# A change to a kernel

A Trainium2 kernel in raw Bass. Each change is traced through the code before it is run; then its result is given, and at the end why.

## The inputs

The reference program's inputs, by name, type and shape:

~~~text
x: float32 [3125, 256]
src: int32 [50000]
dst: int32 [50000]
edge_attr_18: float32 [50000, 18]
edge_type_16: int32 [50000]
L0_gnn_Wqkv: float32 [256, 512]
L0_gnn_bqkv: float32 [512]
L0_gnn_Wk_rpe: float32 [18, 128]
L0_gnn_bk_rpe: float32 [128]
L0_gnn_Wq_rpe: float32 [18, 128]
L0_gnn_bq_rpe: float32 [128]
L1_gnn_relvectors: float32 [16, 256]
L1_gnn_w_ih: float32 [768, 256]
L1_gnn_w_hh: float32 [768, 256]
L1_gnn_b_ih: float32 [768]
L1_gnn_b_hh: float32 [768]
~~~

## The kernel

This version passes the check below. Parts that the changes do not touch are left out, as marked.

~~~python
from contextlib import ExitStack, contextmanager
import concourse.bass as bass
import numpy as np
from concourse import mybir
ALU = mybir.AluOpType
ACT = mybir.ActivationFunctionType
AX_X = mybir.AxisListType.X
F32 = mybir.dt.float32
BF16 = mybir.dt.bfloat16
I32 = mybir.dt.int32
P = 128
N, E = 3125, 50000
DIM, H, D, RP, NREL = 256, 16, 8, 18, 16
DH = H * D
NT = -(-N // P)
NPAD = NT * P
LAST = N - (NT - 1) * P
EP, EC = 125, 400
G = 8
TWO = 2 * G
# ... lines 21 to 26 stand in the diff
REC = 24
C_ONE, C_SRC, C_DST, C_TYPE, C_RANK = 18, 19, 20, 21, 22
# ... lines 29 to 34 stand in the diff
@contextmanager
def chunks(engine, count, body):
    with engine.Fori(0, count // body) as n:
        yield engine.snap(n * body)
# ... lines 39 to 45 left out
def makers(nc, ctx, stage):
# ... lines 47 to 50 left out
    def sem(name):
        sems.append(nc.alloc_semaphore(f"{stage}_{name}"))
        return sems[-1]
    ctx.callback(give_back)
    return (lambda name, shape, dt: ctx.enter_context(nc.sbuf_tensor(f"{stage}_{name}", shape, dt)),
            lambda name, shape, dt: ctx.enter_context(nc.psum_tensor(f"{stage}_{name}", shape, dt)), sem)
class Shared:
    pass
def constants(nc, s, sb):
# ... lines 60 to 62 left out
    s.before = sb("before", [P, P], F32)
    s.after = sb("after", [P, P], F32)
    s.ident = sb("ident", [P, P], F32)
# ... lines 66 to 71 stand in the diff
        sb, pb, sem = makers(nc, ctx, "constants")
        attr = s.tab[0:EP, :, :, :].rearrange("p a b c -> p (a b c)")[:, 0:2 * EC * RP].bitcast(F32)
        ints = [sb(f"ints{k}", [EP, EC], I32) for k in range(3)]
        tmp = [sb(f"shifted{k}", [EP, EC], I32) for k in range(4)]
        keysT = [sb(f"keysT{k}", [100, E // 100], I32) for k in range(2)]
        hiTi = [sb(f"hiTi{k}", [100, E // 100], I32) for k in range(2)]
# ... lines 78 to 85 left out
        loads, loaded_attr, loadedT = sem("loads"), sem("loaded_attr"), sem("loadedT")
        iotas, filled, base_done, dve_done = sem("iotas"), sem("filled"), sem("base_done"), sem("dve_done")
        next_in, flag_step, most_turned = sem("next_in"), sem("flag_step"), sem("most_turned")
        pads, hi_out, attr_done = sem("pads"), sem("hi_out"), sem("attr_done")
        with nc.Block() as block:
# ... lines 91 to 124 left out
            def _(pe):
                pe.wait_ge(flag_step, 4)
                pe.transpose(ps_most[0:1, 0:EP], most[:, :], s.ident[0:EP, 0:EP]).then_inc(most_turned, 1)
            @block.vector
            def _(dve):
                dve.memset(following[:, EC - 1:EC], N).then_inc(flag_step, 1)
                dve.memset(pad[:, :], 0.0).then_inc(base_done, 1)
                dve.wait_ge(base_done, 1)
                dve.memset(pad[:, DIM + DH + C_SRC:DIM + DH + C_SRC + 1], -1.0).then_inc(base_done, 1)
                dve.memset(pad[:, DIM + DH + C_DST:DIM + DH + C_DST + 1], -1.0).then_inc(base_done, 1)
                dve.memset(s.ones[:, :], 1.0).then_inc(dve_done, 1)
# ... lines 136 to 141 stand in the diff
                dve.tensor_copy(s.pcol[:, :], pcol_i[:, :]).then_inc(dve_done, 1)
                dve.wait_ge(filled, 4)
                dve.tensor_copy(s.ident_b[:, :], s.ident[:, :]).then_inc(dve_done, 1)
# ... lines 145 to 151 stand in the diff
                for k in range(2):
                    dve.tensor_scalar(tmp[2 * k][:, :], ints[k][:, :], 7, None, ALU.arith_shift_right).then_inc(dve_done, 1)
                    dve.tensor_scalar(tmp[2 * k + 1][:, :], ints[k][:, :], 127, None, ALU.bitwise_and).then_inc(dve_done, 1)
                    dve.tensor_copy(s.key[k][:, :], ints[k][:, :]).then_inc(dve_done, 1)
                for k, c in enumerate((C_SRC, C_DST, C_TYPE)):
# ... lines 157 to 163 stand in the diff
                dve.tensor_reduce(most[:, :], drop[:, :], AX_X, ALU.max).then_inc(flag_step, 1)
                dve.wait_ge(most_turned, 1)
# ... lines 166 to 169 left out
                for k in range(2):
                    dve.tensor_copy(s.hi[k][:, :], tmp[2 * k][:, :]).then_inc(dve_done, 1)
                    dve.tensor_copy(s.lo[k][:, :], tmp[2 * k + 1][:, :]).then_inc(dve_done, 1)
def stage_schedule(nc, s, k):
    with ExitStack() as ctx:
        sb, pb, sem = makers(nc, ctx, f"schedule{k}")
# ... lines 176 to 184 left out
        step = sem("step")
# ... lines 186 to 188 left out
        pre, pt, pst = psum[0][0:NT, 0:2], psum[1][:, 0:J], psum[2][:, 0:J]
# ... lines 190 to 192 left out
            def _(pool):
                pool.iota(iotaj_i[:, :], pattern=[[1, J]], base=0, channel_multiplier=0).then_inc(iota_made, 1)
            @block.tensor
            def _(pe):
                pe.wait_ge(step, 6)
                pe.matmul(pre, s.after[0:NT, 0:NT], small[:, 0:2], start=True, stop=True).then_inc(sums, 1)
                pe.wait_ge(step, 15)
                pe.matmul(pt, wide[:, 0, :], gone[:, :], start=True, stop=True).then_inc(sums, 1)
                pe.matmul(pst, wide[:, 1, :], gone[:, :], start=True, stop=True).then_inc(sums, 1)
# ... lines 202 to 204 left out
                def link(ins):
                    n[0] += 1
                    ins.then_inc(step, 1)
                    dve.wait_ge(step, n[0])
# ... lines 209 to 233 left out
def stage_count_project(nc, s, io):
    K = EC // NT
    with ExitStack() as ctx:
        sb, pb, sem = makers(nc, ctx, "count")
        hist = [pb(f"hist{k}", [P, 512], F32) for k in range(2)]
        ps = pb("proj", [P, 512], F32)
        Lr = [sb(f"Lr{k}", [EP, K, P], BF16) for k in range(2)]
        Hr = [sb(f"Hr{k}", [EP, K, NT], BF16) for k in range(2)]
        zero = sb("zero", [EP, P], BF16)
        xT = s.scores_or_h[:, 0:2 * NPAD].rearrange("p (a n) -> p a n", a=2)
# ... lines 244 to 252 stand in the diff
        lo_made = [sem(f"lo_made{k}") for k in range(2)]
        hi_made = [sem(f"hi_made{k}") for k in range(2)]
        zeroed, ended, kept, loads = sem("zeroed"), sem("ended"), sem("kept"), sem("loads")
        made, scaled, copied, x_cut = sem("made"), sem("scaled"), sem("copied"), sem("x_cut")
        wa_in, wa_cut, wa_placed = sem("wa_in"), sem("wa_cut"), sem("wa_placed")
        top, mid, sub1, sub2 = sem("top"), sem("mid"), sem("sub1"), sem("sub2")
        with nc.Block() as block:
            @block.sync
            def _(sp):
                for a in range(2):
# ... lines 263 to 265 left out
                    sp.dma_start(W[:, a, DIM:DIM + DH], w[:, DH:2 * DH]).then_inc(loads, 16)
                    sp.dma_start(W[:, a, DIM + DH:], w[:, 0:DH]).then_inc(loads, 16)
                sp.dma_start(b[:, 0:DIM], io["bqkv"][:, 2 * DH:]).then_inc(loads, 16)
                sp.dma_start(b[:, DIM:DIM + DH], io["bqkv"][:, DH:2 * DH]).then_inc(loads, 16)
                sp.dma_start(b[:, DIM + DH:], io["bqkv"][:, 0:DH]).then_inc(loads, 16)
                sp.wait_ge(zeroed, 3)
                for a in range(6):
                    for c, name in enumerate("qk"):
# ... lines 274 to 283 stand in the diff
                dve.memset(xT[:, :, N:NPAD], 0.0).then_inc(zeroed, 1)
                dve.memset(Wa[:, :], 0.0).then_inc(zeroed, 1)
                dve.sem_inc(made, 1)
                dve.wait_ge(loads, 16 * 11)
                dve.wait_ge(zeroed, 2)
# ... lines 289 to 329 left out
            def _(act):
                act.sem_inc(copied, 1)
                act.sem_inc(scaled, 1)
                with act.Fori(0, NT) as t:
                    act.wait_ge(made, t + 2)
                    act.wait_ge(sub1, t + 1)
                    act.activation(full[:, 0:384], ps[:, 0:384], ACT.Copy).then_inc(copied, 1)
                    act.activation(full[:, 384:512], ps[:, 384:512], ACT.Copy, scale=SCALE).then_inc(scaled, 1)
                    act.wait_ge(copied, t + 2)
                    act.wait_ge(scaled, t + 2)
# ... lines 340 to 349 stand in the diff
                pool.sem_inc(sub2, 1)
                with pool.Fori(0, NT) as t:
                    pool.wait_ge(top, t + 1)
                    pool.wait_ge(sub2, t + 1)
                    pool.tensor_tensor(rest[:, None, :], full[:, None, :], s.tab[:, bass.ds(t, 1), 0, :], ALU.subtract).then_inc(sub1, 1)
                    pool.wait_ge(mid, t + 1)
# ... lines 356 to 364 stand in the diff
        sb, pb, sem = makers(nc, ctx, f"rank{k}")
        hist = pb("hist", [P, 512], F32)
        look = [pb(f"look{a}", [P, 512], F32) for a in range(4)]
        Lr = sb("Lr", [EP, TWO, P], BF16)
# ... lines 369 to 375 left out
        snap = sb("snap", [NT, G, P], F32)
# ... lines 377 to 380 left out
        off_made, hT_made, snapped, looked, ranked = sem("off_made"), sem("hT_made"), sem("snapped"), sem("looked"), sem("ranked")
# ... lines 382 to 384 left out
            def _(sp):
                with when(sp, flag):
                    with chunks(sp, EC, TWO) as i:
                        for half in range(2):
                            g = i + half * G
                            sp.wait_ge(compared, g + G)
                            sp.dma_start(keyb[:, half, :, :], keyT[None, bass.ds(g, G), :].to_broadcast([P, G, EP])).then_inc(key_in[half], 16)
                            sp.wait_ge(hT_made, g + G)
                            sp.dma_start(hib[:, half, :, :], s.hiT2[k][None, bass.ds(g, G), :].to_broadcast([32, G, EP])).then_inc(hi_in[half], 16)
# ... lines 394 to 450 left out
                            def prepare(q):
                                dve.tensor_scalar(Lr[:, half * G + q, :], s.iota_b[0:EP, :], s.lo[k][:, bass.ds(g + q, 1)], None,
                                                  ALU.is_equal).then_inc(lo_made, 1)
                                dve.wait_ge(looked, g + q + 1 + G)
                                dve.scalar_tensor_tensor(out=same[:, q, :], in0=keyb[0:EP, half, q, :],
                                                         scalar=s.key[k][:, bass.ds(g + q, 1)], in1=s.after[0:EP, 0:EP],
                                                         op0=ALU.is_equal, op1=ALU.mult).then_inc(compared, 1)
# ... lines 458 to 474 left out
        sb, pb, sem = makers(nc, ctx, "sort_records")
        out = [sb(f"rec_out{q}", [EP, REC], F32) for q in range(G)]
        at = sb("rec_at", [EP, G], I32)
# ... lines 478 to 481 left out
            def _(dve):
                with when(dve, flag):
                    with chunks(dve, EC, G) as i:
                        for q in range(G):
                            dve.wait_ge(scattered[q], i * 2 + 16)
                            dve.tensor_copy(out[q][:, :], s.rec[:, bass.ds(i + q, 1), :]).then_inc(copied, 1)
                            dve.tensor_copy(at[:, q:q + 1], s.place[:, bass.ds(i + q, 1)]).then_inc(idx_copied, 1)
# ... lines 489 to 505 left out
        sb, pb, sem = makers(nc, ctx, "store_records")
        stored = sem("stored")
        with nc.Block() as block:
            @block.sync
            def _(sp):
                with when(sp, flag):
                    sp.dma_start(s.recs[0:E, :].rearrange("(p c) k -> p (c k)", p=EP),
                                 s.rec[:, :, :].rearrange("p c k -> p (c k)")).then_inc(stored, 16)
                    sp.wait_ge(stored, 16)
def stage_rows(nc, s):
    with ExitStack() as ctx:
        sb, pb, sem = makers(nc, ctx, "rows")
# ... lines 518 to 521 left out
        idx = sb("idx", [P, 2, G], I32)
# ... lines 523 to 529 left out
        valid_made, idxf_made, idx_made, src_kept = sem("valid_made"), sem("idxf_made"), sem("idx_made"), sem("src_kept")
        type_kept = sem("type_kept")
        oh_made, turned, ohT_made, fetched, evicted = sem("oh_made"), sem("turned"), sem("ohT_made"), sem("fetched"), sem("evicted")
# ... lines 533 to 535 left out
            def _(sp):
                first = [sp.alloc_register(f"rows_first{q}") for q in range(G)]
                with chunks(sp, J, TWO) as i:
                    for half in range(2):
                        g = i + half * G
                        sp.load(first, s.start_of[1][0:1, bass.ds(g, G)])
                        sp.wait_ge(rec_free, g + G)
                        for q in range(G):
                            at = sp.snap(first[q], min_val=0, max_val=E)
                            sp.dma_start(rec[:, half, q, :], s.recs[bass.ds(at, P), :]).then_inc(rec_in[half], 16)
# ... lines 546 to 603 left out
                        def turned_copy(q):
                            act.wait_ge(turned, g + q + 1 + G)
                            act.activation(ohT[:, q, :], psT[q % 2][:, 0:P], ACT.Copy).then_inc(ohT_made, 1)
# ... lines 607 to 632 left out
def stage_scores(nc, s, io):
    AHEAD = 2
    with ExitStack() as ctx:
        sb, pb, sem = makers(nc, ctx, "scores")
        psT = [pb(f"psT{a}", [P, 2 * 512], BF16) for a in range(4)]
        psQ = [pb(f"psQ{a}", [P, 512], F32) for a in range(4)]
# ... lines 639 to 642 left out
        turnedT = sb("turnedT", [P, G, 2 * P], BF16)
# ... lines 644 to 648 left out
        oh_made, turned, copied, fetched, keyed = sem("oh_made"), sem("turned"), sem("copied"), sem("fetched"), sem("keyed")
        multiplied, summed, cleared = sem("multiplied"), sem("summed"), sem("cleared")
        with nc.Block() as block:
            @block.sync
            def _(sp):
                first = [sp.alloc_register(f"score_first{q}") for q in range(G)]
                with chunks(sp, J, FOUR) as i:
                    for group in range(4):
                        g, half = i + group * G, group % 2
                        sp.load(first, s.start_of[0][0:1, bass.ds(g, G)])
                        sp.wait_ge(keyed, g + G)
                        for q in range(G):
                            at = sp.snap(first[q], min_val=0, max_val=E)
                            sp.dma_start(km[:, group, q, :], s.rows[bass.ds(at, P), DIM:ROW]).then_inc(km_in[group], 16)
# ... lines 663 to 721 left out
            def _(pe):
# ... lines 723 to 733 left out
                with chunks(pe, J, FOUR) as i:
                    for group in range(4):
                        g, half = i + group * G, group % 2
                        pe.load(tile, s.tile_of[0][0:1, bass.ds(g, G)])
                        for q in range(G):
# ... lines 739 to 741 left out
                                turn(g + G, 1 - half, q + AHEAD - G)
# ... lines 743 to 749 stand in the diff
                                last = pe.matmul(psQ[q // 2][:, at:at + DH], turnedT[:, q, 0:P],
                                                 s.tab[:, bass.ds(t, 1), a, DIM + DH:], start=False, stop=(a == 2),
                                                 skip_group_check=True)
                            last.then_inc(fetched, 1)
            @block.scalar
            def _(act):
                act.sem_inc(copied, 4)
                with chunks(act, J, G) as g:
                    for q in range(G):
                        act.wait_ge(turned, g + q + 1 + TWO)
                        act.wait_ge(fetched, g + q + 1)
                        act.activation(turnedT[:, q, :], psT[q % 4][:, 0:2 * P], ACT.Copy).then_inc(copied, 1)
NG = J // G
def stage_softmax(nc, s):
    L = NG * P
    with ExitStack() as ctx:
        sb, pb, sem = makers(nc, ctx, "softmax")
# ... lines 767 to 785 left out
        step, handed, pe_step, masked, key_rows = sem("step"), sem("handed"), sem("pe_step"), sem("masked"), sem("key_rows")
# ... lines 787 to 795 left out
                def link(ins):
                    n[0] += 1
                    ins.then_inc(step, 1)
                    dve.wait_ge(step, n[0])
# ... lines 800 to 924 left out
        sb, pb, sem = makers(nc, ctx, "attend")
# ... lines 926 to 930 left out
        weighted, copied, oh_made, summed, added, zeroed = (sem("weighted"), sem("copied"), sem("oh_made"),
                                                            sem("summed"), sem("added"), sem("zeroed"))
# ... lines 933 to 958 left out
            def _(act):
                with chunks(act, J, FOUR) as i:
                    for group in range(4):
                        g, half = i + group * G, group % 2
                        act.wait_ge(summed, g + G)
                        act.activation(msg[:, half, :, DIM:UW], s.score[:, bass.ds(g, G), :], ACT.Copy).then_inc(copied, G)
# ... lines 965 to 1000 left out
def stage_norm(nc, s, io):
    with ExitStack() as ctx:
        sb, pb, sem = makers(nc, ctx, "norm")
# ... lines 1004 to 1006 left out
        stats = sb("stats", [P, NT, 6], F32)
        mv = sb("mv", [P, NT, 2], F32)
        std = sb("std", [P, NT], F32)
        rstd = sb("rstd", [P, NT], F32)
        x_in, step, normed, rooted, stored = sem("x_in"), sem("step"), sem("normed"), sem("rooted"), sem("stored")
        full = NT - 1
        with nc.Block() as block:
            @block.sync
            def _(sp):
                sp.wait_ge(step, 1)
                sp.dma_start(x[:, 0:full, :], io["x"][0:full * P, :].rearrange("(t p) f -> p t f", p=P)).then_inc(x_in, 16)
                sp.dma_start(x[0:LAST, full, :], io["x"][full * P:N, :]).then_inc(x_in, 16)
                sp.wait_ge(normed, NT)
                sp.dma_start(s.h_dram[0:full * P, :].rearrange("(t p) f -> p t f", p=P), s.h[:, 0:full, :]).then_inc(stored, 16)
                sp.dma_start(s.h_dram[full * P:N, :], s.h[0:LAST, full, :]).then_inc(stored, 16)
                sp.wait_ge(stored, 32)
            @block.scalar
            def _(act):
                act.wait_ge(step, 5)
                act.activation(std[:, :], mv[:, :, 1], ACT.Sqrt, bias=s.eps[:, 0:1]).then_inc(rooted, 1)
            @block.vector
            def _(dve):
                n = [0]
                def link(ins):
                    n[0] += 1
                    ins.then_inc(step, 1)
                    dve.wait_ge(step, n[0])
# ... lines 1034 to 1036 left out
                for t in range(NT):
                    ins = dve.tensor_tensor(s.h[:, t, :].rearrange("p (h d) -> p h d", h=H),
# ... lines 1039 to 1046 left out
                for t in range(NT):
                    dve.bn_stats(stats[:, t, :], s.h[:, t, :]).then_inc(s.sum_made, 1)
                dve.wait_ge(s.sum_made, 2 * NT)
                for t in range(NT):
                    ins = dve.bn_aggr(mv[:, t, :], stats[:, t, :])
                    if t == NT - 1:
                        link(ins)
                dve.wait_ge(rooted, 1)
                link(dve.reciprocal(rstd[:, :], std[:, :]))
# ... lines 1056 to 1072 stand in the diff
                    for group in range(4):
                        g, half = i + group * G, group % 2
                        pool.wait_ge(idx_made, g + G)
                        pool.sem_inc(s.pool_passed, 1)
                        for q in range(G):
                            pool.wait_ge(summed, g + q + 1)
                            pool.sem_inc(s.pool_passed, 1)
                            pool.indirect_dma_start(
                                out=nbr[half * G + q][:, 0:DIM], out_offset=None, in_=s.h_dram,
                                in_offset=bass.IndirectOffsetOnAxis(ap=idx[:, group, q:q + 1], axis=0)
                            ).then_inc(gathered[half * G + q], 16)
# ... lines 1084 to 1092 stand in the diff
                            pe.wait_ge(gathered[half * G + q], i + 16 + 16 * (group // 2))
                            pe.wait_ge(added, g + q + 1)
                            pe.matmul(ps[q % 4][:, 0:LW], oh[:, half, q, :], nbr[half * G + q][:, :], start=True,
# ... lines 1096 to 1106 stand in the diff
                dve.sem_inc(added, 4)
# ... lines 1108 to 1114 stand in the diff
                                      ALU.is_equal).then_inc(oh_made, 1)
                    dve.tensor_scalar(nbr[slot * G + q][:, DIM:LW], s.iota[:, 0:NREL],
# ... lines 1117 to 1119 left out
                with chunks(dve, J, TWO) as i:
                    for half in range(2):
                        g = i + half * G
                        dve.load(tile, s.tile_of[1][0:1, bass.ds(g, G)])
                        for q in range(G):
                            onehot(g + G, 1 - half, q)
                            t = dve.snap(tile[q], min_val=0, max_val=NT - 1)
                            dve.wait_ge(summed, g + q + 1 + TWO)
                            dve.wait_ge(added, g + q + 4)
# ... lines 1129 to 1134 stand in the diff
        psX = [pb(f"psX{a}", [P, 512], F32) for a in range(2)]
# ... lines 1136 to 1189 stand in the diff
                                  start=True, stop=False)
# ... lines 1191 to 1270 stand in the diff
    s.rows = dram("rows", (EPAD, ROW), F32)
    s.recs = dram("recs", (EPAD, REC), F32)
    s.h_dram = dram("h_rows", (N, DIM), F32)
    s.hiT = [dram(f"hiT{k}", (E,), F32) for k in range(2)]
    s.hiT2 = [a.rearrange("(c p) -> c p", p=EP) for a in s.hiT]
    with ExitStack() as ctx:
        sb = lambda n, sh, dt: ctx.enter_context(nc.sbuf_tensor(n, sh, dt))
        constants(nc, s, sb)
        s.sum_made = ctx.enter_context(nc.semaphore("sum_made"))
        s.pool_passed = ctx.enter_context(nc.semaphore("pool_passed"))
        s.sum_made2 = ctx.enter_context(nc.semaphore("sum_made2"))
# ... lines 1282 to 1301 stand in the diff
                    s.rec = sbe("rec", [EP, EC, REC], F32)
                    s.most_drop = sbe("most_drop", [1, 1], F32)
                    s.unsorted = sbe("unsorted", [1, 1], I32)
                    s.sorted = sbe("sorted", [1, 1], I32)
# ... lines 1306 to 1319 left out
                stage_scores(nc, s, io)
            stage_softmax(nc, s)
            s.acc = sbl("acc", [P, NT, UW], F32)
# ... lines 1323 to 1329 stand in the diff
    import concourse.bacc as bacc
# ... lines 1331 to 1347 left out
    io = {name: nc.dram_tensor(f"in_{name}", a.shape, mybir.dt.from_np(a.dtype), kind="ExternalInput").ap()
# ... lines 1349 to 1353 left out
~~~

## The check

Each version is built for the chip and then run in the instruction-level simulator with its race detector on. The run must end, and the outputs must be finite and agree with the reference within bounds. A version can fail by a data race, a semaphore race, a deadlock, NaN or inf, wrong values, a read of memory that it has not written, or a refusal by the build. The simulator fills memory that was never written with NaN and refuses most reads of bytes that still belong to an earlier tile.

## Change 1, to the kernel above

~~~diff
--- before.py
+++ after.py
@@ -21,6 +21,7 @@
 FOUR = 4 * G
 J = -(-((E + NT * (P - 1)) // P) // FOUR) * FOUR
 EPAD = E + P
+NH = 2 * (J // FOUR)
 SCALE = D ** -0.5
 BIG = 1e30
 SKIP = float(1 << 17)
@@ -29,6 +30,7 @@
 ROW = DIM + DH + REC
 KM = DH + REC
 RA = RP + 1
+PW = 2 * DH + 4 * DIM
 UW = DIM + H
 LW = DIM + NREL
 EPS_SOFTMAX, EPS_NORM = 1e-16, 1e-5
@@ -66,6 +68,7 @@
     s.ident_b = sb("ident_b", [P, P], BF16)
     s.ones = sb("ones", [P, P], F32)
     s.negp = sb("negp", [P, 1], F32)
+    s.ones_b = sb("ones_b", [6, P], BF16)
     s.eps = sb("eps", [P, 2], F32)
 def stage_constants(nc, s, io):
     with ExitStack() as ctx:
@@ -136,6 +139,7 @@
                 dve.memset(s.rec[:, :, C_ONE:C_ONE + 1], 1.0).then_inc(dve_done, 1)
                 dve.memset(s.rec[:, :, REC - 1:REC], 0.0).then_inc(dve_done, 1)
                 dve.memset(s.eps[:, 0:1], EPS_NORM).then_inc(dve_done, 1)
+                dve.memset(s.ones_b[:, :], 1.0).then_inc(dve_done, 1)
                 dve.wait_ge(iotas, 2)
                 dve.tensor_copy(s.iota[:, :], iota_i[:, :]).then_inc(dve_done, 1)
                 dve.tensor_copy(s.iota_b[:, :], iota_i[:, :]).then_inc(dve_done, 1)
@@ -145,7 +149,7 @@
                 dve.wait_ge(loadedT, 32)
                 for k in range(2):
                     dve.tensor_scalar(hiTi[k][:, :], keysT[k][:, :], 7, None, ALU.arith_shift_right).then_inc(dve_done, 1)
-                dve.wait_ge(dve_done, 10)
+                dve.wait_ge(dve_done, 11)
                 for k in range(2):
                     dve.tensor_copy(hiTf[k][:, :], hiTi[k][:, :]).then_inc(hi_out, 1)
                 dve.wait_ge(loads, 48)
@@ -157,7 +161,7 @@
                     dve.tensor_copy(s.rec[:, :, c], ints[k][:, :]).then_inc(dve_done, 1)
                 dve.wait_ge(next_in, 32)
                 dve.tensor_copy(drop[:, :], following[:, :]).then_inc(flag_step, 1)
-                dve.wait_ge(dve_done, 19)
+                dve.wait_ge(dve_done, 20)
                 dve.wait_ge(flag_step, 2)
                 dve.tensor_tensor(drop[:, :], s.key[1][:, :], drop[:, :], ALU.subtract).then_inc(flag_step, 1)
                 dve.wait_ge(flag_step, 3)
@@ -244,9 +248,9 @@
         W = sb("Wqkv", [P, 2, 512], F32)
         b = sb("bqkv", [1, 512], F32)
         xt = sb("x_tile", [P, 2, P], F32)
-        Wa = sb("Wa", [P, 2 * DH], F32)
-        Wa_rest = sb("Wa_rest", [P, 2 * DH], F32)
-        Wa_part = [sb(f"Wa_part{a}", [P, 2 * DH], BF16) for a in range(2)]
+        Wa = sb("Wa", [P, PW], F32)
+        Wa_rest = s.by_source[:, 0:PW]
+        Wa_part = [sb("Wa_mid", [P, PW], BF16)[:, :], Wa[:, 0:PW // 2].bitcast(BF16)]
         full = sb("full", [P, 512], F32)
         rest = sb("rest", [P, 512], F32)
         counted = [sem(f"counted{k}") for k in range(2)]
@@ -274,10 +278,20 @@
                         cols = slice(c * DH, (c + 1) * DH)
                         sp.dma_start(Wa[a * RA:a * RA + RP, cols], io[f"W{name}_rpe"]).then_inc(wa_in, 16)
                         sp.dma_start(Wa[a * RA + RP:(a + 1) * RA, cols], io[f"b{name}_rpe"]).then_inc(wa_in, 16)
+                for a in range(3):
+                    c = 2 * DH
+                    sp.dma_start(Wa[a:a + 1, c:c + 2 * DIM], io["b_ih"][:, 0:2 * DIM]).then_inc(wa_in, 16)
+                    sp.dma_start(Wa[a:a + 1, c + 3 * DIM:c + 4 * DIM], io["b_ih"][:, 2 * DIM:]).then_inc(wa_in, 16)
+                    sp.dma_start(Wa[3 + a:4 + a, c:c + 3 * DIM], io["b_hh"]).then_inc(wa_in, 16)
                 sp.wait_ge(wa_cut, 4)
-                sp.dma_start(s.W6[3 * RA:5 * RA, :], Wa_part[0][3 * RA:5 * RA, :]).then_inc(wa_placed, 16)
-                sp.dma_start(s.W6[5 * RA:6 * RA, :], Wa_part[1][5 * RA:6 * RA, :]).then_inc(wa_placed, 16)
-                sp.wait_ge(wa_placed, 32)
+                w = slice(0, 2 * DH)
+                sp.dma_start(s.parts[3 * RA:5 * RA, w], Wa_part[0][3 * RA:5 * RA, w]).then_inc(wa_placed, 16)
+                sp.dma_start(s.parts[5 * RA:6 * RA, w], Wa_part[1][5 * RA:6 * RA, w]).then_inc(wa_placed, 16)
+                for a in (0, 3):
+                    for c in range(2):
+                        r = slice(a + 1 + c, a + 2 + c)
+                        sp.dma_start(s.parts[r, 2 * DH:], Wa_part[c][r, 2 * DH:]).then_inc(wa_placed, 16)
+                sp.wait_ge(wa_placed, 96)
             @block.vector
             def _(dve):
                 dve.memset(zero[:, :], 0.0).then_inc(zeroed, 1)
@@ -340,10 +354,10 @@
                     act.activation(s.tab[:, bass.ds(t, 1), 0, :], full[:, None, :], ACT.Copy).then_inc(top, 1)
                     act.wait_ge(sub1, t + 2)
                     act.activation(s.tab[:, bass.ds(t, 1), 1, :], rest[:, None, :], ACT.Copy).then_inc(mid, 1)
-                act.wait_ge(wa_in, 16 * 24)
-                act.activation(s.W6[:, :], Wa[:, :], ACT.Copy).then_inc(wa_cut, 1)
+                act.wait_ge(wa_in, 16 * 33)
+                act.activation(s.parts[:, :], Wa[:, :], ACT.Copy).then_inc(wa_cut, 1)
                 act.wait_ge(wa_cut, 2)
-                act.activation(Wa_part[0][:, :], Wa_rest[:, :], ACT.Copy).then_inc(wa_cut, 1)
+                act.activation(Wa_part[0], Wa_rest, ACT.Copy).then_inc(wa_cut, 1)
             @block.gpsimd
             def _(pool):
                 pool.sem_inc(sub1, 1)
@@ -356,9 +370,9 @@
                     pool.tensor_tensor(s.tab[:, bass.ds(t, 1), 2, :], rest[:, None, :], s.tab[:, bass.ds(t, 1), 1, :],
                                        ALU.subtract).then_inc(sub2, 1)
                 pool.wait_ge(wa_cut, 1)
-                pool.tensor_tensor(Wa_rest[:, :], Wa[:, :], s.W6[:, :], ALU.subtract).then_inc(wa_cut, 1)
+                pool.tensor_tensor(Wa_rest, Wa[:, :], s.parts[:, :], ALU.subtract).then_inc(wa_cut, 1)
                 pool.wait_ge(wa_cut, 3)
-                pool.tensor_tensor(Wa_part[1][:, :], Wa_rest[:, :], Wa_part[0][:, :], ALU.subtract).then_inc(wa_cut, 1)
+                pool.tensor_tensor(Wa_part[1], Wa_rest, Wa_part[0], ALU.subtract).then_inc(wa_cut, 1)
 def stage_rank(nc, s, io, k, flag=None):
     keyT = io[("srcT", "dstT")[k]]
     with ExitStack() as ctx:
@@ -743,7 +757,7 @@
                             pe.wait_ge(copied, g + q + 1 + 4)
                             pe.wait_ge(multiplied, g + q // 2 * 2 + 2)
                             at = q % 2 * 2 * DH
-                            pe.matmul(psQ[q // 2][:, at:at + 2 * DH], turnedT[:, q, P:2 * P], s.W6[:, :], start=True,
+                            pe.matmul(psQ[q // 2][:, at:at + 2 * DH], turnedT[:, q, P:2 * P], s.parts[:, 0:2 * DH], start=True,
                                       stop=False, skip_group_check=True)
                             t = pe.snap(tile[q], min_val=0, max_val=NT - 1)
                             for a in range(3):
@@ -1056,17 +1070,28 @@
                 for t in range(NT):
                     dve.tensor_scalar(s.h[:, t, :], s.h[:, t, :], mv[:, t, 0:1], rstd[:, t:t + 1],
                                       ALU.subtract, ALU.mult).then_inc(normed, 1)
-def stage_neighbours(nc, s):
+def stage_neighbours(nc, s, io):
     with ExitStack() as ctx:
         sb, pb, sem = makers(nc, ctx, "neighbours")
         ps = [pb(f"nb_ps{a}", [P, 512], F32) for a in range(4)]
+        psX = pb("nb_psX", [P, 512], F32)
+        psG = [pb(f"nb_psG{a}", [P, 512], F32) for a in range(2)]
         nbr = [sb(f"nbr{q}", [P, LW], F32) for q in range(TWO)]
         idx = sb("nb_idx", [P, 4, G], I32)
         oh = sb("oh", [P, 2, G, P], F32)
+        wh = sb("wh", [P, 2, 3 * DIM], F32)
+        h_tile = sb("h_tile", [P, DIM], F32)
+        hT = sb("hT", [P, 2, P], F32)
         gathered = [sem(f"gathered{q}") for q in range(TWO)]
         idx_made, typed, oh_made, summed, added, zeroed = (sem("idx_made"), sem("typed"), sem("oh_made"),
                                                            sem("summed"), sem("added"), sem("zeroed"))
+        w_in, h_cut, h_turned, hT_made, gh_made, gh_kept = (sem(n) for n in (
+            "w_in", "h_cut", "h_turned", "hT_made", "gh_made", "gh_kept"))
         with nc.Block() as block:
+            @block.sync
+            def _(sp):
+                for a in range(2):
+                    sp.dma_start(wh[:, a, :], io["whhT"][a * P:(a + 1) * P, :]).then_inc(w_in, 16)
             @block.gpsimd
             def _(pool):
                 with chunks(pool, J, FOUR) as i:
@@ -1084,9 +1109,27 @@
             @block.tensor
             def _(pe):
                 pe.sem_inc(summed, TWO)
-                with chunks(pe, J, FOUR) as i:
+                pe.wait_ge(w_in, 32)
+                def turn_h(t):
+                    pe.wait_ge(h_cut, t + 1)
+                    pe.wait_ge(hT_made, t + 1)
+                    pe.transpose(psX[:, 0:P], h_tile[:, 0:P], s.ident[:, :])
+                    pe.transpose(psX[:, P:2 * P], h_tile[:, P:2 * P], s.ident[:, :]).then_inc(h_turned, 1)
+                def products_h(t):
+                    pe.wait_ge(hT_made, t + 2)
+                    pe.wait_ge(gh_kept, 2 * t + 2)
+                    for c, cols in enumerate((slice(0, 2 * DIM), slice(2 * DIM, 3 * DIM))):
+                        out = psG[c][:, 0:cols.stop - cols.start]
+                        pe.matmul(out, s.ones_b[:, :], s.parts[0:6, 2 * DH + cols.start:2 * DH + cols.stop], start=True,
+                                  stop=False)
+                        for a in range(2):
+                            last = pe.matmul(out, hT[:, a, :], wh[:, a, cols], start=False, stop=(a == 1))
+                        last.then_inc(gh_made, 1)
+                with pe.Fori(0, J // FOUR) as n:
+                    i = pe.snap(n * FOUR)
                     for group in range(4):
                         g, half = i + group * G, group % 2
+                        (turn_h, products_h)[half](2 * n + group // 2)
                         for q in range(G):
                             pe.wait_ge(typed, g + q + 1)
                             pe.wait_ge(oh_made, g + q + 1)
@@ -1096,11 +1139,30 @@
                                       stop=True).then_inc(summed, 1)
             @block.scalar
             def _(act):
-                with chunks(act, J, FOUR) as i:
+                def indices(g, slot):
+                    act.activation(idx[:, slot, :], s.src_of[:, bass.ds(g, G)], ACT.Copy).then_inc(idx_made, G)
+                act.sem_inc(hT_made, 1)
+                act.sem_inc(gh_kept, 2)
+                act.wait_ge(zeroed, 4)
+                for group in range(2):
+                    indices(group * G, group)
+                with act.Fori(0, J // FOUR) as n:
+                    i = act.snap(n * FOUR)
                     for group in range(4):
-                        g = i + group * G
-                        act.wait_ge(summed, g + 1)
-                        act.activation(idx[:, group, :], s.src_of[:, bass.ds(g, G)], ACT.Copy).then_inc(idx_made, G)
+                        g, t = i + group * G, 2 * n + group // 2
+                        act.wait_ge(summed, g + G)
+                        indices(g + TWO, (group + 2) % 4)
+                        if group % 2 == 0:
+                            act.wait_ge(hT_made, t + 1)
+                            act.activation(h_tile[:, None, :], s.h[:, bass.ds(t, 1), :], ACT.Copy).then_inc(h_cut, 1)
+                            act.wait_ge(h_turned, t + 1)
+                            act.wait_ge(gh_kept, 2 * t + 2)
+                            act.activation(hT[:, :, :], psX[:, 0:2 * P].rearrange("p (a n) -> p a n", a=2),
+                                           ACT.Copy).then_inc(hT_made, 1)
+                        else:
+                            act.wait_ge(gh_made, 2 * t + 2)
+                            act.activation(s.gh[:, bass.ds(t, 1), 0:2 * DIM], psG[0][:, None, :], ACT.Copy).then_inc(gh_kept, 1)
+                            act.activation(s.gh[:, bass.ds(t, 1), 2 * DIM:], psG[1][:, None, 0:DIM], ACT.Copy).then_inc(gh_kept, 1)
             @block.vector
             def _(dve):
                 tile = [dve.alloc_register(f"nb_tile{q}") for q in range(G)]
@@ -1108,7 +1170,8 @@
                 dve.memset(s.acc2[:, :, :], 0.0).then_inc(zeroed, 1)
                 dve.memset(s.relD[:, J:J + G], -1.0).then_inc(zeroed, 1)
                 dve.memset(s.type_of[:, J:J + G], 0.0).then_inc(zeroed, 1)
-                dve.wait_ge(zeroed, 3)
+                dve.memset(s.src_of[:, J:J + TWO], 0).then_inc(zeroed, 1)
+                dve.wait_ge(zeroed, 4)
                 def onehot(n, slot, q):
                     dve.wait_ge(summed, n + q + 1)
                     dve.tensor_scalar(oh[:, slot, q, :], s.iota[:, :], s.relD[:, bass.ds(n + q, 1)], None,
@@ -1129,6 +1192,7 @@
                             dve.tensor_tensor(s.acc2[:, bass.ds(t, 1), :], s.acc2[:, bass.ds(t, 1), :],
                                               ps[q % 4][:, None, 0:LW], ALU.add).then_inc(added, 1)
 def stage_gru(nc, s, io, out):
+    BATCH = 5
     with ExitStack() as ctx:
         sb, pb, sem = makers(nc, ctx, "gru")
         psC = pb("psC", [P, 512], F32)
@@ -1136,54 +1200,49 @@
         psRZ = [pb(f"psRZ{a}", [P, 512], F32) for a in range(2)]
         psN = [pb(f"psN{a}", [P, 512], F32) for a in range(2)]
         wi = sb("wi", [P, 2, 3 * DIM], F32)
-        wh = sb("wh", [P, 2, 3 * DIM], F32)
-        bi = sb("bi", [1, 3 * DIM], F32)
-        bh = sb("bh", [1, 3 * DIM], F32)
         rel = sb("rel", [NREL, DIM], F32)
         cT = sb("cT", [NREL, 2, P], F32)
         redT = sb("redT", [P, 2, 2, P], F32)
-        hT = sb("hT", [P, 2, 2, P], F32)
-        rz = sb("rz", [P, 2, 512], F32)
+        pre = sb("pre", [P, 2, 2 * DIM], F32)
+        rz = sb("rz", [P, 3, 2 * DIM], F32)
+        rn = sb("rn", [P, 2, DIM], F32)
+        pre_n = sb("pre_n", [P, 2, DIM], F32)
         nn = sb("nn", [P, 2, DIM], F32)
         w1 = sb("w1", [P, 2, DIM], F32)
-        w2 = sb("w2", [P, 2, DIM], F32)
         stats = sb("stats", [P, 2, 6], F32)
-        mv = sb("mv", [P, 2, 2], F32)
-        std = sb("std", [P, 2], F32)
-        rstd = sb("rstd", [P, 2], F32)
-        y = sb("y", [P, 4, DIM], F32)
+        mv = sb("mv", [P, NT, 2], F32)
+        std = sb("std", [P, NT], F32)
+        rstd = sb("rstd", [P, NT], F32)
+        y = sb("y", [P, NT, DIM], F32)
         loads, c_turned, cT_made, turned, T_made = sem("loads"), sem("c_turned"), sem("cT_made"), sem("turned"), sem("T_made")
         gates, gates_n, sig, tanh_done, rooted = sem("gates"), sem("gates_n"), sem("sig"), sem("tanh_done"), sem("rooted")
-        step = sem("step")
-        stored = [sem(f"stored{a}") for a in range(4)]
-        S = 9
+        gates_added, reset, cand_added, diffed, mixed = (sem(n) for n in ("gates_added", "reset", "cand_added", "diffed", "mixed"))
+        blended, y_made, stats_made, mv_made, inverted, normed, stored = (sem(n) for n in (
+            "blended", "y_made", "stats_made", "mv_made", "inverted", "normed", "stored"))
         with nc.Block() as block:
             @block.sync
             def _(sp):
                 for a in range(2):
                     sp.dma_start(wi[:, a, :], io["wihT"][a * P:(a + 1) * P, :]).then_inc(loads, 16)
-                    sp.dma_start(wh[:, a, :], io["whhT"][a * P:(a + 1) * P, :]).then_inc(loads, 16)
-                sp.dma_start(bi[:, :], io["b_ih"]).then_inc(loads, 16)
-                sp.dma_start(bh[:, :], io["b_hh"]).then_inc(loads, 16)
                 sp.dma_start(rel[:, :], io["rel"]).then_inc(loads, 16)
-                for t in range(NT):
-                    rows = P if t < NT - 1 else LAST
-                    sp.wait_ge(step, S * (t + 1))
-                    sp.dma_start(out[t * P:t * P + rows, :], y[0:rows, t % 4, :]).then_inc(stored[t % 4], 16)
-                for a in range(4):
-                    sp.wait_ge(stored[a], 16 * len(range(a, NT, 4)))
+                full = NT - 1
+                for t in range(0, NT, BATCH):
+                    end = min(t + BATCH, full)
+                    sp.wait_ge(normed, min(t + BATCH, NT))
+                    sp.dma_start(out[t * P:end * P, :].rearrange("(t p) f -> p t f", p=P), y[:, t:end, :]).then_inc(stored, 16)
+                sp.dma_start(out[full * P:N, :], y[0:LAST, full, :]).then_inc(stored, 16)
+                sp.wait_ge(stored, 16 * (NT // BATCH + 1))
             @block.tensor
             def _(pe):
-                pe.wait_ge(loads, 16 * 7)
-                def prepare(t):
-                    b = t % 2
+                pe.wait_ge(loads, 16 * 3)
+                def turn_counts(t):
                     if t >= 1:
                         pe.wait_ge(cT_made, t)
                     pe.transpose(psC[0:NREL, 0:P], s.acc2[:, t, DIM:LW], s.ident[:, :]).then_inc(c_turned, 1)
+                def prepare(t):
+                    b = t % 2
                     if t >= 2:
-                        pe.wait_ge(T_made, 2 * (t - 1))
-                    for a in range(2):
-                        pe.transpose(psX[b][:, 256 + a * P:256 + (a + 1) * P], s.h[:, t, a * P:(a + 1) * P], s.ident[:, :])
+                        pe.wait_ge(T_made, t - 1)
                     pe.wait_ge(cT_made, t + 1)
                     for a in range(2):
                         pe.matmul(psX[b][:, a * P:(a + 1) * P], s.acc2[:, t, a * P:(a + 1) * P], s.ident[:, :],
@@ -1191,80 +1250,112 @@
                         last = pe.matmul(psX[b][:, a * P:(a + 1) * P], rel[:, a * P:(a + 1) * P], cT[:, b, :],
                                          start=False, stop=True)
                     last.then_inc(turned, 1)
+                turn_counts(0)
+                turn_counts(1)
                 prepare(0)
                 for t in range(NT):
                     b = t % 2
+                    if t + 2 < NT:
+                        turn_counts(t + 2)
                     if t + 1 < NT:
                         prepare(t + 1)
-                    pe.wait_ge(T_made, 2 * (t + 1))
+                    pe.wait_ge(T_made, t + 1)
                     if t >= 2:
-                        pe.wait_ge(sig, t - 1)
-                        pe.wait_ge(step, S * (t - 2) + 2)
-                    pe.matmul(psRZ[b][:, :], s.ones[0:1, :], bi[:, 0:512], start=True, stop=False)
-                    pe.matmul(psRZ[b][:, :], s.ones[0:1, :], bh[:, 0:512], start=False, stop=False)
+                        pe.wait_ge(gates_added, t - 1)
+                        pe.wait_ge(cand_added, t - 1)
                     for a in range(2):
-                        pe.matmul(psRZ[b][:, :], redT[:, b, a, :], wi[:, a, 0:512], start=False, stop=False)
+                        last = pe.matmul(psRZ[b][:, :], redT[:, b, a, :], wi[:, a, 0:2 * DIM], start=(a == 0), stop=(a == 1))
+                    last.then_inc(gates, 1)
+                    pe.matmul(psN[b][:, 0:DIM], s.ones_b[:, :], s.parts[0:6, 2 * DH + 3 * DIM:], start=True, stop=False)
                     for a in range(2):
-                        last = pe.matmul(psRZ[b][:, :], hT[:, b, a, :], wh[:, a, 0:512], start=False, stop=(a == 1))
-                    last.then_inc(gates, 1)
-                    pe.matmul(psN[b][:, 0:DIM], s.ones[0:1, :], bi[:, 512:], start=True, stop=False)
-                    for a in range(2):
-                        pe.matmul(psN[b][:, 0:DIM], redT[:, b, a, :], wi[:, a, 512:], start=False, stop=(a == 1))
-                    pe.matmul(psN[b][:, DIM:], s.ones[0:1, :], bh[:, 512:], start=True, stop=False)
-                    for a in range(2):
-                        last = pe.matmul(psN[b][:, DIM:], hT[:, b, a, :], wh[:, a, 512:], start=False, stop=(a == 1))
+                        last = pe.matmul(psN[b][:, 0:DIM], redT[:, b, a, :], wi[:, a, 2 * DIM:], start=False, stop=(a == 1))
                     last.then_inc(gates_n, 1)
             @block.scalar
             def _(act):
-                def copies(t):
+                def counts_copy(t):
+                    act.wait_ge(c_turned, t + 1)
+                    if t >= 2:
+                        act.wait_ge(turned, t - 1)
+                    act.activation(cT[:, t % 2, :], psC[0:NREL, 0:P], ACT.Copy).then_inc(cT_made, 1)
+                def turned_copy(t):
                     b = t % 2
-                    act.wait_ge(c_turned, t + 1)
-                    act.activation(cT[:, b, :], psC[0:NREL, 0:P], ACT.Copy).then_inc(cT_made, 1)
                     act.wait_ge(turned, t + 1)
                     if t >= 2:
                         act.wait_ge(gates_n, t - 1)
-                    act.activation(redT[:, b, :, :], psX[b][:, 0:256].rearrange("p (a n) -> p a n", a=2), ACT.Copy).then_inc(T_made, 1)
-                    act.activation(hT[:, b, :, :], psX[b][:, 256:512].rearrange("p (a n) -> p a n", a=2), ACT.Copy).then_inc(T_made, 1)
-                copies(0)
-                for t in range(NT):
-                    b = t % 2
+                    act.activation(redT[:, b, :, :], psX[b][:, 0:2 * P].rearrange("p (a n) -> p a n", a=2), ACT.Copy).then_inc(T_made, 1)
+                counts_copy(0)
+                counts_copy(1)
+                turned_copy(0)
+                for t in range(NT + 1):
+                    if t + 2 < NT:
+                        counts_copy(t + 2)
                     if t + 1 < NT:
-                        copies(t + 1)
-                    act.wait_ge(gates, t + 1)
-                    if t >= 2:
-                        act.wait_ge(step, S * (t - 2) + 5)
-                    act.activation(rz[:, b, :], psRZ[b][:, :], ACT.Sigmoid).then_inc(sig, 1)
-                    act.wait_ge(step, S * t + 2)
-                    act.activation(nn[:, b, :], w2[:, b, :], ACT.Tanh).then_inc(tanh_done, 1)
-                    act.wait_ge(step, S * t + 7)
-                    act.activation(std[:, b:b + 1], mv[:, b, 1:2], ACT.Sqrt, bias=s.eps[:, 0:1]).then_inc(rooted, 1)
+                        turned_copy(t + 1)
+                    if t < NT:
+                        act.wait_ge(gates_added, t + 1)
+                        if t >= 3:
+                            act.wait_ge(mixed, t - 2)
+                        act.activation(rz[:, t % 3, :], pre[:, t % 2, :], ACT.Sigmoid).then_inc(sig, 1)
+                    if t >= 1:
+                        act.wait_ge(cand_added, t)
+                        if t >= 3:
+                            act.wait_ge(blended, t - 2)
+                        act.activation(nn[:, (t - 1) % 2, :], pre_n[:, (t - 1) % 2, :], ACT.Tanh).then_inc(tanh_done, 1)
+                    if t >= 2 and (t - 1) % BATCH == 0:
+                        act.wait_ge(mv_made, t - 1)
+                        act.activation(std[:, t - 1 - BATCH:t - 1], mv[:, t - 1 - BATCH:t - 1, 1], ACT.Sqrt,
+                                       bias=s.eps[:, 0:1]).then_inc(rooted, 1)
+                act.wait_ge(mv_made, NT)
+                act.activation(std[:, NT - BATCH:NT], mv[:, NT - BATCH:NT, 1], ACT.Sqrt, bias=s.eps[:, 0:1]).then_inc(rooted, 1)
             @block.vector
             def _(dve):
-                n = [0]
-                def link(ins):
-                    n[0] += 1
-                    ins.then_inc(step, 1)
-                    dve.wait_ge(step, n[0])
-                for t in range(NT):
+                def gate_sums(t):
+                    b = t % 2
+                    dve.wait_ge(gates, t + 1)
+                    if t >= 2:
+                        dve.wait_ge(sig, t - 1)
+                    dve.tensor_tensor(pre[:, b, :], psRZ[b][:, :], s.gh[:, t, 0:2 * DIM], ALU.add).then_inc(gates_added, 1)
+                def candidate_sums(t):
                     b = t % 2
                     dve.wait_ge(sig, t + 1)
+                    dve.tensor_tensor(rn[:, b, :], rz[:, t % 3, 0:DIM], s.gh[:, t, 2 * DIM:], ALU.mult).then_inc(reset, 1)
                     dve.wait_ge(gates_n, t + 1)
-                    link(dve.tensor_tensor(w1[:, b, :], rz[:, b, 0:DIM], psN[b][:, DIM:], ALU.mult))
-                    link(dve.tensor_tensor(w2[:, b, :], w1[:, b, :], psN[b][:, 0:DIM], ALU.add))
+                    dve.wait_ge(reset, t + 1)
+                    if t >= 2:
+                        dve.wait_ge(tanh_done, t - 1)
+                    dve.tensor_tensor(pre_n[:, b, :], rn[:, b, :], psN[b][:, 0:DIM], ALU.add).then_inc(cand_added, 1)
+                def output(t):
+                    b = t % 2
                     dve.wait_ge(tanh_done, t + 1)
-                    link(dve.tensor_tensor(w1[:, b, :], s.h[:, t, :], nn[:, b, :], ALU.subtract))
-                    link(dve.tensor_tensor(w2[:, b, :], rz[:, b, DIM:], w1[:, b, :], ALU.mult))
-                    link(dve.tensor_tensor(w1[:, b, :], w2[:, b, :], nn[:, b, :], ALU.add))
-                    dve.tensor_tensor(w2[:, b, :], w1[:, b, :], s.h[:, t, :], ALU.add).then_inc(s.sum_made2, 1)
-                    dve.wait_ge(s.sum_made2, t + 1)
-                    link(dve.bn_stats(stats[:, b, :], w2[:, b, :]))
-                    link(dve.bn_aggr(mv[:, b, :], stats[:, b, :]))
-                    dve.wait_ge(rooted, t + 1)
-                    link(dve.reciprocal(rstd[:, b:b + 1], std[:, b:b + 1]))
-                    if t >= 4:
-                        dve.wait_ge(stored[t % 4], 16 * (t // 4))
-                    link(dve.tensor_scalar(y[:, t % 4, :], w2[:, b, :], mv[:, b, 0:1], rstd[:, b:b + 1],
-                                           ALU.subtract, ALU.mult))
+                    dve.tensor_tensor(w1[:, b, :], s.h[:, t, :], nn[:, b, :], ALU.subtract).then_inc(diffed, 1)
+                    dve.wait_ge(diffed, t + 1)
+                    dve.tensor_tensor(y[:, t, :], rz[:, t % 3, DIM:], w1[:, b, :], ALU.mult).then_inc(mixed, 1)
+                    dve.wait_ge(mixed, t + 1)
+                    dve.tensor_tensor(w1[:, b, :], y[:, t, :], nn[:, b, :], ALU.add).then_inc(blended, 1)
+                    dve.wait_ge(blended, t + 1)
+                    dve.tensor_tensor(y[:, t, :], w1[:, b, :], s.h[:, t, :], ALU.add).then_inc(y_made, 1)
+                    dve.wait_ge(y_made, t + 1)
+                    dve.bn_stats(stats[:, b, :], y[:, t, :]).then_inc(stats_made, 1)
+                    dve.wait_ge(stats_made, t + 1)
+                    dve.bn_aggr(mv[:, t, :], stats[:, b, :]).then_inc(mv_made, 1)
+                def normalise(k):
+                    tiles = range(k * BATCH, (k + 1) * BATCH)
+                    dve.wait_ge(rooted, k + 1)
+                    dve.reciprocal(rstd[:, tiles[0]:tiles[-1] + 1], std[:, tiles[0]:tiles[-1] + 1]).then_inc(inverted, 1)
+                    dve.wait_ge(inverted, k + 1)
+                    for t in tiles:
+                        dve.tensor_scalar(y[:, t, :], y[:, t, :], mv[:, t, 0:1], rstd[:, t:t + 1],
+                                          ALU.subtract, ALU.mult).then_inc(normed, 1)
+                for t in range(NT + 2):
+                    if t < NT:
+                        gate_sums(t)
+                    if 1 <= t <= NT:
+                        candidate_sums(t - 1)
+                    if t >= 2:
+                        output(t - 2)
+                    if t >= 3 and (t - 2) % BATCH == 0 and t - 2 < NT:
+                        normalise((t - 2) // BATCH - 1)
+                normalise(NT // BATCH - 1)
 def build(nc, io, out, upto=99):
     s = Shared()
     dram = lambda n, sh, dt: nc.dram_tensor(n, sh, dt, kind="Internal").ap()
@@ -1282,20 +1373,21 @@
         s.tile_of = [sb(f"tile_of{k}", [1, J], I32) for k in range(2)]
         s.start_of = [sb(f"start_of{k}", [1, J], I32) for k in range(2)]
         s.base = [sb(f"base{k}", [P, J], F32) for k in range(2)]
+        s.parts = sb("parts", [P, PW], BF16)
         s.relD = sb("relD", [P, J + G], F32)
-        s.src_of = sb("src_of", [P, J], I32)
+        s.src_of = sb("src_of", [P, J + TWO], I32)
         s.type_of = sb("type_of", [P, J + G], F32)
         s.scores_or_h = sb("scores_or_h", [P, J * H], F32)
         s.score = s.scores_or_h[:, :].rearrange("p (j h) -> p j h", h=H)
-        s.h = s.scores_or_h[:, 0:NT * DIM].rearrange("p (t d) -> p t d", d=DIM)
+        s.h = s.scores_or_h[:, 0:NH * DIM].rearrange("p (t d) -> p t d", d=DIM)
         with ExitStack() as layer0:
             sbl = lambda n, sh, dt: layer0.enter_context(nc.sbuf_tensor(n, sh, dt))
-            s.relS = sbl("relS", [P, J + G], F32)
-            s.validS = sbl("validS", [P, J], F32)
-            s.src_key = sbl("src_key", [P, J], F32)
+            s.by_source = sbl("by_source", [P, max(PW, 3 * J + G)], F32)
+            s.validS = s.by_source[:, 0:J]
+            s.src_key = s.by_source[:, J:2 * J]
+            s.relS = s.by_source[:, 2 * J:3 * J + G]
             with ExitStack() as tables:
                 s.tab = tables.enter_context(nc.sbuf_tensor("tab", [P, NT, 3, 512], BF16))
-                s.W6 = tables.enter_context(nc.sbuf_tensor("W6", [P, 2 * DH], BF16))
                 with ExitStack() as early:
                     sbe = lambda n, sh, dt: early.enter_context(nc.sbuf_tensor(n, sh, dt))
                     s.start = [sbe(f"start{k}", [NT, P], F32) for k in range(2)]
@@ -1323,7 +1415,8 @@
             stage_attend(nc, s)
             stage_norm(nc, s, io)
         s.acc2 = sb("acc2", [P, NT, LW], F32)
-        stage_neighbours(nc, s)
+        s.gh = sb("gh", [P, NH, 3 * DIM], F32)
+        stage_neighbours(nc, s, io)
         stage_gru(nc, s, io, out)
 def kernel(x, src, dst, edge_attr_18, edge_type_16, L0_gnn_Wqkv, L0_gnn_bqkv, L0_gnn_Wk_rpe, L0_gnn_bk_rpe,
            L0_gnn_Wq_rpe, L0_gnn_bq_rpe, L1_gnn_relvectors, L1_gnn_w_ih, L1_gnn_w_hh, L1_gnn_b_ih, L1_gnn_b_hh):
~~~

### Trace

1. Hunks in order.
- Constants: `NH = 2 * (J // FOUR)`, `PW = 2 * DH + 4 * DIM`, new `s.ones_b` [6, P] bf16, one more `dve_done` increment, waits 10→11 and 19→20.
- Count stage: `Wa` widened to PW. `Wa_rest` is placed in `s.by_source`, `Wa_part[1]` is placed over `Wa`, `s.W6` becomes `s.parts`, and there are nine more loads and four more placing DMAs.
- Scores: the operand is `s.parts[:, 0:2 * DH]`.
- Neighbours: new `psX`, `psG`, `wh`, `h_tile`, `hT`; ACT runs two index groups ahead; `s.gh` is filled.
- GRU: rewritten as a pipeline with separate semaphores; `y` holds every tile.
- Build: `s.by_source` views, wider `s.src_of`, `s.gh`.

2. Numbers: NT = 25, LAST = 53, J = 416, J // 32 = 13, NH = 26, PW = 1280. `s.h` takes 26·256 = 6656 columns, exactly J·H = 6656. `s.by_source` is max(1280, 1256) = 1280 wide.

3. `dve_done`: ones, two `rec` memsets, eps, `ones_b`, iota, iota_b, pcol, ident_b and two `hiTi` give 11. Two passes of three make 17, and three `rec` columns make 20. Both waits match.

4. Bias parts. `wa_in` gets 24 + 9 = 33 DMAs, and ACT waits for `16 * 33`. The loads follow `wait_ge(zeroed, 3)`, so unnamed cells of `Wa` are zero. Does writing `Wa_part[1]` over `Wa` destroy a live operand? ACT reads `Wa` before `wa_cut` 1, Pool reads it before 2, ACT's mid copy makes 3, and Pool's last write waits for 3. All readers have finished. Placing waits for 4; 2 + 4 DMAs give 96. Row 1 receives mid, row 2 low, rows 4 and 5 likewise for `b_hh`. Columns 0:512 therefore sum both biases over six rows, 512:768 hold `b_hh` n, and 768:1024 hold `b_ih` n, the slices the two later matmuls take. The `w = slice(...)` in `sp` makes `w` local; its earlier use `w[:, DH:2 * DH]` sits under left-out lines inside the loop over `a`, which presumably bind it.

5. `by_source` holds `Wa_rest` during the count stage. Its views are `validS`, `src_key` and `relS`. Writers of `relS` and `validS` are left out, so their timing is not settled by the printed lines. Bytes 0:J·4 and so on do not overlap between the three views.

6. Neighbours, index slots. `indices(g + TWO, (group + 2) % 4)` overwrites the slot read by the gathers of tiles g−16..g−9. Is that gather over? ACT waits `summed >= g + G`. With the initial 16, that means tiles through g−9 are multiplied, and each matmul waited for its gather. Closed exactly. The last group reads `src_of[:, 424:432]`, written by the fourth memset, and ACT waits `zeroed` 4. Pool at g = 32 needs `idx_made` 40; the two early calls plus groups 0, 1, 2 give 40.

7. Neighbours, h path, first trip. `hT_made` starts at 1 and `gh_kept` at 2. ACT group 0 writes `h_tile` (`h_cut` 1); PE transposes (`h_turned` 1); ACT writes `hT` (`hT_made` 2). PE at group 1 runs `products_h(0)` needing 2 and 2, making `gh_made` 2; ACT evacuates, `gh_kept` 4. At t = 1 the transpose needs `hT_made` 2, so `psX` has been copied; `hT` is rewritten after `gh_kept` 4, hence after the products. `h_tile` is rewritten after ACT waited `h_turned` 1. Can ACT and PE block each other? ACT at group 1 needs `summed` 16, already there, then only `gh_made`. At g = 16 it needs 24, tiles 0..7, which PE finishes before `turn_h(1)`. No cycle.

8. Last trip n = 12, t = 24 and 25. `s.h[:, 25]` is columns 6400:6656, score columns 400..415. The attend stage copies `s.score` over all J, so these bytes were written. They land in `gh[:, 25]`, which the GRU never reads.

9. PSUM. Neighbours use 4 + 1 + 2 = 7 banks, the GRU 1 + 2 + 2 + 2 = 7. `psG[0]` holds 512 fp32, one bank. In `psG` only the bias matmul has `start=True`; in `psN` too, and the old second group in that bank is gone. The Trainium skill's PSUM page warns that another engine on the same bank and quadrant collides; each ACT or DVE read here waits for the group's last matmul, and PE's next write waits for `gh_kept`, `cand_added`, `gates_added`, `cT_made` or `T_made`.

10. GRU start. PE's `turn_counts(1)` needs `cT_made` 1 from ACT's prologue. `turn_counts(2)` needs 2, also prologue. ACT's `turned_copy(0)` needs `turned` 1 from `prepare(0)`. ACT at t = 0 runs `counts_copy(2)` and `turned_copy(1)` before waiting `gates_added` 1, so PE at t = 1 finds `cT_made` 3. `cT` reuse waits `turned >= t - 1`; `redT` reuse waits `gates_n >= t - 1`.

11. GRU middle, t = 6. ACT waits `mv_made` 5. DVE trip 6 does `gate_sums(6)` (PE needs `T_made` 7, given at ACT t = 5), `candidate_sums(5)` (`sig` 6), `output(4)` (`tanh_done` 5, given at ACT t = 5). No piece needs ACT's square root. DVE trip 7 needs `tanh_done` 6, which ACT raises before that root, then `rooted` 1. `rz` slot 0 at t = 3 waits `mixed` 1, the last reader of tile 0; `nn` waits `blended`.

12. Same-engine reuse on DVE. `rn[b]` at tile t follows `sig` t+1, which ACT raised after waiting `cand_added` t−1. `stats[b]` is rewritten at t after `diffed` t, an instruction later on the queue than `bn_aggr(t-2)`. The Trainium skill's PSUM page calls the Vector queue strict FIFO, and the norm stage likewise links only its last `bn_aggr`. `w1` follows `y_made`. These are ordered.

13. GRU end. Roots at t = 6, 11, 16, 21 plus the final one make 5; normalisations at trips 7, 12, 17, 22 plus the final one make 5. Stores: five blocks, the last cut to tiles 20..23, plus 53 rows, 16·6 = 96, the wait. Gates: `gh` carries both r and z biases and `b_hh` n; `rn` multiplies only the recurrent n part. The formula is intact.

14. Space in the GRU, bytes per partition: gh 79872, acc2 27200, scores 26624, GRU tiles 54720, together 188416. Parts, base, relD, src_of, type_of, tile_of and start_of add 17664; constants add about 3344, the three left-out allocations taken as iota, iota_b and pcol. The sum is 209424 against about 212,800. It fits with about 3.3 KiB left. The count stage grows about 7 KiB in all; its total cannot be formed from the printed lines.

15. Weighing: no printed access is unordered. The riskiest is the early index rewrite, closed by `act.wait_ge(summed, g + G)`. Residual risk lies in tight space and left-out `by_source` users. A pass is expected.

Verdict before the run: it passes the check (chance of passing: 81 in 100).

### Result

The version passed the check.

## Why change 1 passed

A near version deadlocked:

~~~text
DeadlockException: Deadlock detected!
simulate(): machine quiescent with 5 timeline(s) still parked — deadlock:
  Core 0: PE waits for ACT, ACT waits for PE.
  The program has branches, so an instruction said to be still to come may never run.
  Core 0: PE is stuck at I-8869 (EventSemaphore, just before kernel.py:1116): neighbours_h_cut (Sem126) is 0 and must be >= 1. ACT I-9169 (Activation, kernel.py:1157) would add 1, but comes 4 instructions after I-11515, where ACT is stuck; 1 more instruction would add to it.
[cut]
~~~

From that version to this one:

~~~diff
--- before.py
+++ after.py
@@ -1141,5 +1141,4 @@
             def _(act):
                 def indices(g, slot):
-                    act.wait_ge(summed, g + 1)
                     act.activation(idx[:, slot, :], s.src_of[:, bass.ds(g, G)], ACT.Copy).then_inc(idx_made, G)
                 act.sem_inc(hT_made, 1)
@@ -1152,4 +1151,5 @@
                     for group in range(4):
                         g, t = i + group * G, 2 * n + group // 2
+                        act.wait_ge(summed, g + G)
                         indices(g + TWO, (group + 2) % 4)
                         if group % 2 == 0:
~~~

The place most easily broken is the first trip of the neighbours loop, where ACT and PE feed each other. PE runs `turn_h` before any matmul of the trip and waits for `h_cut` 1. ACT raises it only after `indices(g + TWO, (group + 2) % 4)`. The line that holds is `act.wait_ge(summed, g + G)`: at g = 0 it asks 8, and `pe.sem_inc(summed, TWO)` already gave 16. At any even group PE has issued tiles up to g−1, which can bring 16 + g, enough for g + 8. The same value protects the slot: it means the matmuls through tile g−9 are done, so the gathers of tiles g−16..g−9 have read it.

In the near version the wait stood inside `indices` as `act.wait_ge(summed, g + 1)`, called with g + 16. At g = 0 it asked 17, one matmul that PE issues only after `turn_h(0)`. The message fits: PE stuck on `neighbours_h_cut` at 0, with its ACT increment behind a stuck ACT instruction. That instruction is likely this wait; its semaphore is not named. The rule, from code and message: in-order queues may not each wait for work queued behind the other's wait. The kernel before the change also had `g + 1`, but there g was the group's own, not g + 16: at g = 0 it asked 1, against the initial 16.

On a chip. No chip run of this version is shown, and a pass in the simulator leaves that open.

The trace in hindsight. The forecast was right. Steps 6 and 7 decided it: the slot bound g−9 is exact, and step 7 tests groups 1 and 2 for a cycle. It leaves out group 0, the near version's failing point, where the wait is 8 against 16.

Step 9 is false in "PE's next write waits for `gh_kept`, `cand_added`, `gates_added`, `cT_made` or `T_made`": the neighbours `psX` is guarded by `hT_made`, and its `ps` by `added`.

The pass settles for the checker the `w` binding guessed in step 4, the `by_source` writers left open in step 5, and the space in step 14, whose sum rests on three guessed constants. Step 8 infers the score writers, which are left out.

To carry over. When a wait is moved into a helper that is called with an index running ahead, recompute its value for the first trip against the semaphore's starting count. Check that the other engine can reach that count before it needs anything queued behind the wait.
